# Conditional channel mixing, top-2 routed LoRA projection and residual add

A Trainium2 kernel in raw Bass, and a series of changes to it. Each change is traced through the code, then its result is given.

The kernel processes 64 batch items as 32 pairs, two items to the 128 partitions, with two slots for the pair buffers and the loops in hand-synchronised engine programs. The tensor engine mixes channels with a block-diagonal `w_pair`, which also transposes, then projects onto 1160 columns held in three PSUM banks. Each fp32 operand of the projection and of the expert product is split into a high and a low float32r part by the scalar and vector engines, and three products of these parts are summed. The vector engine picks two of eight experts, scales the low-rank part, and adds the finished sums to `res`, where gpsimd has placed `x` plus bias. Counting semaphores order the engines, and also conflicting accesses of one engine to a buffer, apart from the tensor engine's accumulating matmuls.

## The reference

~~~python
import numpy as np
import jax
import jax.numpy as jnp
def _softmax(x, axis=-1):
    return jax.nn.softmax(x, axis=axis)
def _gelu(x):
    return jax.nn.gelu(x, approximate=True)
def _silu(x):
    return jax.nn.silu(x)
def _sigmoid(x):
    return jax.nn.sigmoid(x)
def _layernorm(x, axis=-1, eps=1e-05):
    m = jnp.mean(x, axis=axis, keepdims=True)
    v = jnp.var(x, axis=axis, keepdims=True)
    return (x - m) / jnp.sqrt(v + eps)
def _scatter_add(tgt, idx, src, axis=0):
    return tgt.at[idx].add(src)
def _segment_sum(src, seg, n):
    return jax.ops.segment_sum(src, seg, n)
kernel_name = 'mk_adaln_ffn_d1_seqx_r4_e3015e'
def setup_inputs(seed: int=0):
    np.random.seed(seed)
    _w = jnp.asarray
    def _rec_inputs():
        import jax
        import jax.numpy as jnp
        _rk = jax.random.key(seed)
        x = -7.109e-05 + 0.9999 * jax.random.normal(jax.random.fold_in(_rk, 1), (64, 64, 1024), jnp.float32)
        _lenS = 64 - jax.random.randint(jax.random.fold_in(_rk, 7), (64,), 0, max(1, 64 // 4) + 1, jnp.int32)
        _lenS2 = 64 - jax.random.randint(jax.random.fold_in(_rk, 8), (64,), 0, max(1, 64 // 4) + 1, jnp.int32)
        itok_B_0_15 = jax.random.randint(jax.random.fold_in(_rk, 11), (64,), 0, 16, jnp.int32)
        return (x, itok_B_0_15)
    x, itok_B_0_15 = _rec_inputs()
    def _L0_cond_setup():
        import jax, jax.numpy as jnp
        import numpy as np
        NUM_CONDITIONS = 16
        IN_CH = 64
        OUT_CH = 64
        B = 64
        T = 1024
        key = jax.random.key(seed)
        k_x, k_w, k_c = jax.random.split(key, 3)
        x = jax.random.normal(k_x, (B, IN_CH, T), dtype=jnp.float32)
        bound = float(np.sqrt(6.0 / IN_CH))
        weights = jax.random.uniform(k_w, (NUM_CONDITIONS, IN_CH, OUT_CH), dtype=jnp.float32, minval=-bound, maxval=bound)
        condition = jax.random.randint(k_c, (B,), 0, NUM_CONDITIONS, dtype=jnp.int64)
        return {'x': x, 'weights': weights, 'condition': condition}
    _L0_cond_all = _L0_cond_setup()
    _L0_cond_in = {k: v for k, v in _L0_cond_all.items() if k in ('weights',)}
    del _L0_cond_all
    def _L0_ffn_setup():
        import jax, jax.numpy as jnp
        import numpy as np
        B, S, D_IN, D_OUT = (2, 512, 1024, 1024)
        E, K, R = (8, 2, 16)
        SCALING = 32.0 / 16.0
        key = jax.random.key(seed)
        ks = jax.random.split(key, 6)
        x = jax.random.normal(ks[0], (B, S, D_IN), dtype=jnp.float32)
        gate_w = jax.random.normal(ks[1], (E, D_IN), dtype=jnp.float32) * 0.02
        base_w = jax.random.normal(ks[2], (D_OUT, D_IN), dtype=jnp.float32) * 0.02
        base_b = jax.random.normal(ks[3], (D_OUT,), dtype=jnp.float32) * 0.02
        lora_A = jax.random.normal(ks[4], (E, R, D_IN), dtype=jnp.float32) * 0.02
        lora_B = jax.random.normal(ks[5], (E, D_OUT, R), dtype=jnp.float32) * 0.02
        return {'x': x, 'gate_w': gate_w, 'base_w': base_w, 'base_b': base_b, 'lora_A': lora_A, 'lora_B': lora_B}
    _L0_ffn_all = _L0_ffn_setup()
    _L0_ffn_in = {k: v for k, v in _L0_ffn_all.items() if k in ('gate_w', 'base_w', 'base_b', 'lora_A', 'lora_B')}
    del _L0_ffn_all
    return {'x': x, 'itok_B_0_15': itok_B_0_15, 'L0_cond_weights': _L0_cond_in['weights'], 'L0_ffn_gate_w': _L0_ffn_in['gate_w'], 'L0_ffn_base_w': _L0_ffn_in['base_w'], 'L0_ffn_base_b': _L0_ffn_in['base_b'], 'L0_ffn_lora_A': _L0_ffn_in['lora_A'], 'L0_ffn_lora_B': _L0_ffn_in['lora_B']}
def reference(x, itok_B_0_15, L0_cond_weights, L0_ffn_gate_w, L0_ffn_base_w, L0_ffn_base_b, L0_ffn_lora_A, L0_ffn_lora_B):
    import jax
    import jax.numpy as jnp
    def _L0_cond_ref(x, weights, condition):
        import jax, jax.numpy as jnp
        import numpy as np
        NUM_CONDITIONS = 16
        IN_CH = 64
        OUT_CH = 64
        B = 64
        T = 1024
        W = weights[condition]
        return jnp.einsum('bct,bcd->bdt', x, W)
    def _L0_ffn_ref(x, gate_w, base_w, base_b, lora_A, lora_B):
        import jax, jax.numpy as jnp
        import numpy as np
        B, S, D_IN, D_OUT = (2, 512, 1024, 1024)
        E, K, R = (8, 2, 16)
        SCALING = 32.0 / 16.0
        gate_logits = jnp.einsum('bsd,ed->bse', x, gate_w)
        weights, selected = jax.lax.top_k(gate_logits, K)
        weights = jax.nn.softmax(weights.astype(jnp.float32), axis=2).astype(x.dtype)
        result = jnp.einsum('bsd,od->bso', x, base_w) + base_b
        w_full = jnp.sum(jax.nn.one_hot(selected, E, dtype=x.dtype) * weights[..., None], axis=2)
        low = jnp.einsum('bsd,erd->ebsr', x, lora_A)
        lora_out = jnp.einsum('ebsr,eor,bse->bso', low, lora_B, w_full)
        result = result + SCALING * lora_out
        return result
    x = x + _L0_ffn_ref(_L0_cond_ref(x, L0_cond_weights, itok_B_0_15), L0_ffn_gate_w, L0_ffn_base_w, L0_ffn_base_b, L0_ffn_lora_A, L0_ffn_lora_B)
    return x
_drawn_inputs = setup_inputs
def setup_inputs(seed=0):
    import zlib
    import numpy as np
    out = dict(_drawn_inputs(seed))
    spreads = {}
    factors = {'L0_ffn_base_b': 4.057}
    for name, (base, spread) in spreads.items():
        noise = np.random.default_rng([zlib.crc32(name.encode()), seed]).standard_normal(out[name].shape)
        drawn = base * np.exp(spread * noise) if base else spread * noise
        out[name] = jnp.asarray(drawn.astype(out[name].dtype))
    for name, factor in factors.items():
        out[name] = (out[name] * factor).astype(out[name].dtype)
    return out
~~~

## The kernel

This version passes the check below.

~~~python
from contextlib import ExitStack
import concourse.bass as bass
from concourse import mybir
ALU = mybir.AluOpType
ACT = mybir.ActivationFunctionType
F32 = mybir.dt.float32
F32R = mybir.dt.float32r
I32 = mybir.dt.int32
U32 = mybir.dt.uint32
AX_X = mybir.AxisListType.X
P = 128
TOP_K = 2
SCALING = 32.0 / 16.0
def adaln_ffn_kernel(
    nc: bass.Bass,
    x: bass.AP,
    condition: bass.AP,
    cond_w: bass.AP,
    proj_w: bass.AP,
    lora_b: bass.AP,
    base_b: bass.AP,
    out: bass.AP,
):
    B, CH, T = x.shape
    O = out.shape[2]
    ER = lora_b.shape[0]
    N = proj_w.shape[1]
    NE = N - O - ER
    RANK = ER // NE
    KT = T // P
    CONDITIONS = cond_w.shape[1] // CH
    PAIRS = B * CH // P
    HALF_K = KT // 2
    assert 2 * CH == P and ER == P and KT % 2 == 0 and PAIRS % 2 == 0 and O % 8 == 0
    BW = (N + 2) // 3 + (N + 2) // 3 % 2
    BANKS = [(0, BW), (BW, 2 * BW), (2 * BW, N)]
    TAIL = O - 2 * BW
    RANKS = (TAIL, TAIL + ER)
    GATES = (TAIL + ER, TAIL + ER + NE)
    STAGES = 4
    x_pairs = x.rearrange("(n two) c t -> n (two c) t", two=2)
    out_pairs = out.rearrange("(n two) c o -> n (two c) o", two=2)
    with ExitStack() as ctx:
        def sb(name, shape, dt):
            return ctx.enter_context(nc.sbuf_tensor(name, shape, dt))
        def sem(name):
            return ctx.enter_context(nc.semaphore(name))
        w_raw = sb("w_raw", [P, STAGES, N], F32)
        w_hi = sb("w_hi", [P, KT, N], F32R)
        w_lo = sb("w_lo", [P, KT, N], F32R)
        lb_raw = sb("lb_raw", [P, O], F32)
        lb_hi = sb("lb_hi", [P, O], F32R)
        lb_lo = sb("lb_lo", [P, O], F32R)
        bias = sb("bias", [P, O], F32)
        cw = sb("cw", [P, cond_w.shape[1]], F32)
        cond_sb = sb("cond_sb", [1, B], I32)
        ident = sb("ident", [P, P], F32)
        earlier = sb("earlier", [P, NE, NE], F32)
        x_sb = sb("x_sb", [P, 2, T], F32)
        w_pair = sb("w_pair", [P, 2, P], F32)
        y_hi = sb("y_hi", [P, 2, KT, P], F32R)
        y_lo = sb("y_lo", [P, 2, KT, P], F32R)
        res = sb("res", [P, 2, O], F32)
        logits_sb = sb("logits_sb", [P, NE], F32)
        top = sb("top", [P, 1], F32)
        below = sb("below", [P, NE], F32)
        exps = sb("exps", [P, NE], F32)
        greater = sb("greater", [P, NE, NE], F32)
        ties = sb("ties", [P, NE, NE], F32)
        rank = sb("rank", [P, NE], F32)
        chosen = sb("chosen", [P, NE], F32)
        sum_exps = sb("sum_exps", [P, 1], F32)
        scale = sb("scale", [P, 1], F32)
        gate = sb("gate", [P, NE], F32)
        low = sb("low", [P, ER], F32)
        lowT_hi = sb("lowT_hi", [P, P], F32R)
        lowT_lo = sb("lowT_lo", [P, P], F32R)
        acc = ctx.enter_context(nc.psum_tensor("acc", [P, 2, 3, 512], F32))
        mixed = ctx.enter_context(nc.psum_tensor("mixed", [P, 2, 512], F32))
        cond_in = sem("cond_in")
        cw_in = sem("cw_in")
        w_in = [sem(f"w_in{i}") for i in range(STAGES)]
        lb_in = sem("lb_in")
        bias_in = sem("bias_in")
        w_hi_ready = sem("w_hi_ready")
        w_ready = sem("w_ready")
        lb_hi_ready = sem("lb_hi_ready")
        lb_ready = sem("lb_ready")
        w_pair_zero = sem("w_pair_zero")
        ident_zero = sem("ident_zero")
        consts_ready = sem("consts_ready")
        x_in = [sem("x_in0"), sem("x_in1")]
        stored = [sem("stored0"), sem("stored1")]
        sel_ready = sem("sel_ready")
        mix_done = sem("mix_done")
        y_hi_ready = sem("y_hi_ready")
        y_ready = sem("y_ready")
        proj_done = sem("proj_done")
        logits_ready = sem("logits_ready")
        top_ready = sem("top_ready")
        below_ready = sem("below_ready")
        exp_ready = sem("exp_ready")
        compared = sem("compared")
        ties_ready = sem("ties_ready")
        ahead_ready = sem("ahead_ready")
        rank_ready = sem("rank_ready")
        chosen_ready = sem("chosen_ready")
        sum_exps_ready = sem("sum_exps_ready")
        scale_ready = sem("scale_ready")
        gate_ready = sem("gate_ready")
        low_ready = sem("low_ready")
        lowT_done = sem("lowT_done")
        lowT_hi_ready = sem("lowT_hi_ready")
        lowT_ready = sem("lowT_ready")
        lora_done = sem("lora_done")
        sum_ready = sem("sum_ready")
        res_ready = sem("res_ready")
        block = ctx.enter_context(nc.Block())
        LOOPS = (PAIRS - 4) // 2
        @block.sync
        def _(sp):
            sp.dma_start(cond_sb[:, :], condition).then_inc(cond_in, 16)
            for half in range(2):
                sp.dma_start(cw[half * CH:(half + 1) * CH, :], cond_w).then_inc(cw_in, 16)
            def load_x(j, c):
                sp.dma_start(x_sb[:, c % 2, :], x_pairs[2 * j + c]).then_inc(x_in[c % 2], 16)
            load_x(0, 0)
            for k in range(KT):
                if k >= STAGES:
                    sp.wait_ge(w_hi_ready, k - STAGES + 1)
                    sp.wait_ge(w_ready, k - STAGES + 1)
                sp.dma_start(w_raw[:, k % STAGES, :], proj_w[k * P:(k + 1) * P, :]).then_inc(w_in[k % STAGES], 16)
                if k == 2:
                    load_x(0, 1)
            sp.dma_start(bias[:, :], base_b.partition_broadcast(P)).then_inc(bias_in, 16)
            sp.dma_start(lb_raw[:, :], lora_b).then_inc(lb_in, 16)
            def step(j, c, first=False, last=False):
                s = 2 * j + c
                if not last:
                    mixed_halves = 2 * s + 2 if type(j) is int else sp.snap(2 * s + 2)
                    sp.wait_ge(sum_ready, s + 1)
                    sp.wait_ge(mix_done, mixed_halves)
                    load_x(j, c + 2)
                if not first:
                    store(j, c - 1)
            def store(j, c):
                sp.wait_ge(res_ready, 2 * j + c + 1)
                sp.dma_start(out_pairs[2 * j + c], res[:, c % 2, :]).then_inc(stored[c % 2], 16)
            step(0, 0, first=True)
            step(0, 1)
            with sp.Fori(0, LOOPS) as j:
                for u in (2, 3):
                    step(j, u)
            for s in (PAIRS - 2, PAIRS - 1):
                step(0, s, last=True)
            last = PAIRS - 1
            sp.wait_ge(res_ready, PAIRS)
            sp.dma_start(out_pairs[last, :, 0:BW], res[:, last % 2, 0:BW]).then_inc(stored[last % 2], 16)
            sp.dma_start(out_pairs[last, :, 2 * BW:O], res[:, last % 2, 2 * BW:O]).then_inc(stored[last % 2], 16)
            sp.wait_ge(res_ready, PAIRS + 1)
            sp.dma_start(out_pairs[last, :, BW:2 * BW], res[:, last % 2, BW:2 * BW]).then_inc(stored[last % 2], 16)
            sp.wait_ge(stored[0], 16 * (PAIRS // 2))
            sp.wait_ge(stored[1], 16 * (PAIRS // 2 + 2))
        @block.gpsimd
        def _(pool):
            nc.gpsimd.memset(w_pair[:, :, :], 0.0).then_inc(w_pair_zero, 1)
            nc.gpsimd.memset(ident[:, :], 0.0).then_inc(ident_zero, 1)
            nc.gpsimd.memset(earlier[:, :, :], 0.0).then_inc(ident_zero, 1)
            pool.wait_ge(ident_zero, 2)
            for e in range(1, NE):
                nc.gpsimd.memset(earlier[:, e, 0:e], 1.0).then_inc(consts_ready, 1)
            nc.gpsimd.affine_select(out=ident[:, :], in_=ident[:, :], compare_op=ALU.not_equal, fill=1.0, base=0,
                                    pattern=[[-1, P]], channel_multiplier=1).then_inc(consts_ready, 1)
            def select(j, c):
                if c >= 2:
                    pool.wait_ge(mix_done, 2 * (2 * j + c) - 2)
                pool.wait_ge(sum_ready, 2 * j + c - 1) if c >= 2 else pool.wait_ge(consts_ready, NE)
                for b in range(2):
                    if b == 1 or c == 1:
                        pool.wait_ge(sel_ready, 2 * (2 * j + c) + b)
                    half = slice(b * CH, (b + 1) * CH)
                    cond = pool.value_load(cond_sb[0:1, bass.ds(4 * j + 2 * c + b, 1)], min_val=0,
                                           max_val=CONDITIONS - 1)
                    nc.gpsimd.tensor_copy(w_pair[half, c % 2, half], cw[half, bass.ds(cond * CH, CH)]) \
                        .then_inc(sel_ready, 1)
            def add_bias(j, c):
                if c >= 2:
                    pool.wait_ge(stored[c % 2], 16 * (j + c // 2))
                pool.wait_ge(x_in[c % 2], 16 * (j + c // 2 + 1))
                pool.wait_ge(sel_ready, 2 * min(PAIRS, 2 * j + c + 2) if type(j) is int else 2 * (2 * j + c + 2))
                nc.gpsimd.tensor_tensor(res[:, c % 2, :], x_sb[:, c % 2, :], bias[:, :], ALU.add).then_inc(sum_ready, 1)
            pool.wait_ge(cond_in, 16)
            pool.wait_ge(cw_in, 32)
            pool.wait_ge(w_pair_zero, 1)
            select(0, 0)
            select(0, 1)
            pool.wait_ge(bias_in, 16)
            add_bias(0, 0)
            select(0, 2)
            add_bias(0, 1)
            select(0, 3)
            with pool.Fori(0, LOOPS) as j:
                for u in (2, 3):
                    add_bias(j, u)
                    select(j, u + 2)
            add_bias(0, PAIRS - 2)
            add_bias(0, PAIRS - 1)
        @block.scalar
        def _(act):
            def y_high(j, c, h):
                if c >= 2:
                    act.wait_ge(proj_done, 2 * j + c - 1)
                act.wait_ge(mix_done, 2 * (2 * j + c) + h + 1)
                nc.scalar.copy(y_hi[:, c % 2, h * HALF_K:(h + 1) * HALF_K, :],
                               mixed[:, h, :].rearrange("p (k m) -> p k m", m=P)).then_inc(y_hi_ready, 1)
            def gate_exp(j, c):
                act.wait_ge(below_ready, 2 * j + c + 1)
                nc.scalar.activation(exps[:, :], below[:, :], ACT.Exp).then_inc(exp_ready, 1)
            def lowT_high(j, c):
                act.wait_ge(lowT_done, 2 * j + c + 1)
                if c >= 1:
                    act.wait_ge(lora_done, 2 * j + c)
                nc.scalar.copy(lowT_hi[:, :], mixed[:, 0, 0:P]).then_inc(lowT_hi_ready, 1)
            for k in range(KT):
                if k == 0:
                    y_high(0, 0, 0)
                if k == 1:
                    y_high(0, 0, 1)
                act.wait_ge(w_in[k % STAGES], 16 * (k // STAGES + 1))
                nc.scalar.copy(w_hi[:, k, :], w_raw[:, k % STAGES, :]).then_inc(w_hi_ready, 1)
            act.wait_ge(lb_in, 16)
            nc.scalar.copy(lb_hi[:, :], lb_raw[:, :]).then_inc(lb_hi_ready, 1)
            def step(j, c, first=False, last=False):
                if not first:
                    gate_exp(j, c - 1)
                    lowT_high(j, c - 1)
                if not last:
                    y_high(j, c + 1, 0)
                    y_high(j, c + 1, 1)
            step(0, 0, first=True)
            step(0, 1)
            with act.Fori(0, LOOPS) as j:
                for u in (2, 3):
                    step(j, u)
            step(0, PAIRS - 2)
            step(0, PAIRS - 1, last=True)
            gate_exp(0, PAIRS - 1)
            lowT_high(0, PAIRS - 1)
        @block.vector
        def _(dve):
            def y_low(j, c, h):
                dve.wait_ge(y_hi_ready, 2 * (2 * j + c) + h + 1)
                ks = slice(h * HALF_K, (h + 1) * HALF_K)
                nc.vector.tensor_tensor(y_lo[:, c % 2, ks, :], mixed[:, h, :].rearrange("p (k m) -> p k m", m=P),
                                        y_hi[:, c % 2, ks, :].bitcast(F32), ALU.subtract).then_inc(y_ready, 1)
            def gating(j, c):
                n = 2 * j + c + 1
                logits = logits_sb[:, :]
                here = logits.unsqueeze(2).broadcast_to([P, NE, NE])
                other = logits.unsqueeze(1).broadcast_to([P, NE, NE])
                dve.wait_ge(proj_done, n)
                nc.vector.tensor_copy(logits_sb[:, :], acc[:, c % 2, 2, GATES[0]:GATES[1]]).then_inc(logits_ready, 1)
                dve.wait_ge(logits_ready, n)
                nc.vector.reduce_max(top[:, :], logits, AX_X).then_inc(top_ready, 1)
                nc.vector.tensor_tensor(ties[:, :, :], other, here, ALU.is_equal).then_inc(compared, 1)
                dve.wait_ge(top_ready, n)
                nc.vector.tensor_scalar(below[:, :], logits, top[:, :], None, ALU.subtract).then_inc(below_ready, 1)
                nc.vector.tensor_tensor(greater[:, :, :], other, here, ALU.is_gt).then_inc(compared, 1)
                dve.wait_ge(compared, 2 * n)
                nc.vector.tensor_tensor(ties[:, :, :], ties[:, :, :], earlier[:, :, :], ALU.mult) \
                    .then_inc(ties_ready, 1)
                dve.wait_ge(ties_ready, n)
                nc.vector.tensor_tensor(greater[:, :, :], greater[:, :, :], ties[:, :, :], ALU.add) \
                    .then_inc(ahead_ready, 1)
                dve.wait_ge(ahead_ready, n)
                nc.vector.reduce_sum(rank[:, :], greater[:, :, :], AX_X).then_inc(rank_ready, 1)
                dve.wait_ge(rank_ready, n)
                dve.wait_ge(exp_ready, n)
                nc.vector.scalar_tensor_tensor(out=chosen[:, :], in0=rank[:, :], scalar=float(TOP_K), in1=exps[:, :],
                                               op0=ALU.is_lt, op1=ALU.mult).then_inc(chosen_ready, 1)
                dve.wait_ge(chosen_ready, n)
                nc.vector.reduce_sum(sum_exps[:, :], chosen[:, :], AX_X).then_inc(sum_exps_ready, 1)
                dve.wait_ge(sum_exps_ready, n)
                nc.vector.reciprocal(scale[:, :], sum_exps[:, :]).then_inc(scale_ready, 1)
                dve.wait_ge(scale_ready, n)
                nc.vector.tensor_scalar(gate[:, :], chosen[:, :], scale[:, :], SCALING, ALU.mult, ALU.mult) \
                    .then_inc(gate_ready, 1)
                dve.wait_ge(gate_ready, n)
                if c >= 1:
                    dve.wait_ge(lowT_done, n - 1)
                nc.vector.tensor_tensor(low[:, :].rearrange("p (e r) -> p e r", r=RANK),
                                        acc[:, c % 2, 2, RANKS[0]:RANKS[1]].rearrange("p (e r) -> p e r", r=RANK),
                                        gate[:, :].unsqueeze(2).broadcast_to([P, NE, RANK]), ALU.mult) \
                    .then_inc(low_ready, 1)
            def lowT_low(j, c):
                n = 2 * j + c + 1
                dve.wait_ge(lowT_hi_ready, n)
                nc.vector.tensor_tensor(lowT_lo[:, :], mixed[:, 0, 0:P], lowT_hi[:, :].bitcast(F32), ALU.subtract) \
                    .then_inc(lowT_ready, 1)
            def finish(j, c):
                n = 2 * j + c + 1
                dve.wait_ge(lora_done, n)
                dve.wait_ge(sum_ready, n)
                add_bank(c, slice(0, 2))
                add_bank(c, 2).then_inc(res_ready, 1)
            def add_bank(c, b):
                if type(b) is slice:
                    part = res[:, c % 2, 0:2 * BW].rearrange("p (b m) -> p b m", b=2)
                    return nc.vector.tensor_tensor(part, acc[:, c % 2, b, 0:BW], part, ALU.add)
                lo, hi = BANKS[b][0], min(BANKS[b][1], O)
                part = res[:, c % 2, lo:hi]
                return nc.vector.tensor_tensor(part, acc[:, c % 2, b, 0:hi - lo], part, ALU.add)
            for k in range(KT):
                if k == 0:
                    y_low(0, 0, 0)
                if k == 1:
                    y_low(0, 0, 1)
                dve.wait_ge(w_hi_ready, k + 1)
                nc.vector.tensor_tensor(w_lo[:, k, :], w_raw[:, k % STAGES, :], w_hi[:, k, :].bitcast(F32),
                                        ALU.subtract).then_inc(w_ready, 1)
            dve.wait_ge(lb_hi_ready, 1)
            nc.vector.tensor_tensor(lb_lo[:, :], lb_raw[:, :], lb_hi[:, :].bitcast(F32), ALU.subtract) \
                .then_inc(lb_ready, 1)
            dve.wait_ge(consts_ready, NE)
            def step(j, c, first=False, last=False):
                if not first:
                    gating(j, c - 1)
                    lowT_low(j, c - 1)
                if not last:
                    y_low(j, c + 1, 0)
                    y_low(j, c + 1, 1)
                if not first:
                    finish(j, c - 1)
            step(0, 0, first=True)
            step(0, 1)
            with dve.Fori(0, LOOPS) as j:
                for u in (2, 3):
                    step(j, u)
            step(0, PAIRS - 2)
            step(0, PAIRS - 1, last=True)
            gating(0, PAIRS - 1)
            lowT_low(0, PAIRS - 1)
            dve.wait_ge(lora_done, PAIRS)
            dve.wait_ge(sum_ready, PAIRS)
            add_bank(PAIRS - 1, 2)
            add_bank(PAIRS - 1, 0).then_inc(res_ready, 1)
            dve.wait_ge(lora_done, PAIRS + 1)
            add_bank(PAIRS - 1, 1).then_inc(res_ready, 1)
        @block.tensor
        def _(pe):
            PRODUCTS = [(y_hi, w_hi), (y_hi, w_lo), (y_lo, w_hi)]
            def project(c, k, b, product):
                y_part, w_part = PRODUCTS[product]
                lo, hi = BANKS[b]
                return nc.tensor.matmul(acc[:, c % 2, b, 0:hi - lo], y_part[:, c % 2, k, :], w_part[:, k, lo:hi],
                                        start=(k == 0 and product == 0), stop=(k == KT - 1 and product == 2))
            def mix(j, c, h):
                pair = 2 * j + c
                if h == 0:
                    pe.wait_ge(x_in[c % 2], 16 * (j + c // 2 + 1))
                    pe.wait_ge(sel_ready, 2 * pair + 2)
                for k in range(HALF_K):
                    t = (h * HALF_K + k) * P
                    last = nc.tensor.matmul(mixed[:, h, k * P:(k + 1) * P], x_sb[:, c % 2, t:t + P],
                                            w_pair[:, c % 2, :], start=True, stop=True)
                last.then_inc(mix_done, 1)
            def transpose_low(j, c):
                pe.wait_ge(low_ready, 2 * j + c + 1)
                nc.tensor.transpose(mixed[:, 0, 0:P], low[:, :], ident[:, :]).then_inc(lowT_done, 1)
            def experts(c, b):
                lo, hi = BANKS[b][0], min(BANKS[b][1], O)
                for low_part, lb_part in ((lowT_hi, lb_hi), (lowT_hi, lb_lo), (lowT_lo, lb_hi)):
                    last = nc.tensor.matmul(acc[:, c % 2, b, 0:hi - lo], low_part[:, :], lb_part[:, lo:hi],
                                            start=False, stop=(low_part is lowT_lo), skip_group_check=True)
                return last
            def first_step():
                for k in range(KT):
                    if k % HALF_K == 0:
                        pe.wait_ge(y_hi_ready, k // HALF_K + 1)
                    pe.wait_ge(w_hi_ready, k + 1)
                    for b in range(3):
                        project(0, k, b, 0)
                    pe.wait_ge(w_ready, k + 1)
                    for b in range(3):
                        project(0, k, b, 1)
                    if k % HALF_K == 0:
                        pe.wait_ge(y_ready, k // HALF_K + 1)
                    for b in range(3):
                        done = project(0, k, b, 2)
                    if k == 4:
                        mix(0, 1, 0)
                    if k == 5:
                        mix(0, 1, 1)
                done.then_inc(proj_done, 1)
            def step(j, c):
                s = 2 * j + c
                if c >= 2:
                    pe.wait_ge(res_ready, s - 1)
                for k in range(KT):
                    if k % HALF_K == 0:
                        pe.wait_ge(y_ready, 2 * s + k // HALF_K + 1)
                    for product in range(3):
                        for b in range(3):
                            done = project(c, k, b, product)
                    if k == 2:
                        transpose_low(j, c - 1)
                    if k == 3:
                        pe.wait_ge(lowT_ready, s)
                        mix(j, c + 1, 0)
                    if k == 4:
                        mix(j, c + 1, 1)
                    if k == 5:
                        for b in range(3):
                            last = experts(c - 1, b)
                        last.then_inc(lora_done, 1)
                done.then_inc(proj_done, 1)
            def last_step(c):
                pe.wait_ge(res_ready, c - 1)
                pe.wait_ge(y_ready, 2 * c + 2)
                for b in (2, 0, 1):
                    for k in range(KT):
                        for product in range(3):
                            done = project(c, k, b, product)
                        if b == 2 and k == 5:
                            transpose_low(0, c - 1)
                    if b == 2:
                        done.then_inc(proj_done, 1)
                        pe.wait_ge(lowT_ready, c)
                        for before in range(3):
                            last = experts(c - 1, before)
                        last.then_inc(lora_done, 1)
                    if b == 0:
                        transpose_low(0, c)
                        pe.wait_ge(lowT_ready, c + 1)
                        experts(c, 2)
                        experts(c, 0).then_inc(lora_done, 1)
                    if b == 1:
                        experts(c, 1).then_inc(lora_done, 1)
            pe.wait_ge(consts_ready, NE)
            mix(0, 0, 0)
            mix(0, 0, 1)
            first_step()
            pe.wait_ge(lb_ready, 1)
            step(0, 1)
            with pe.Fori(0, LOOPS) as j:
                for u in (2, 3):
                    step(j, u)
            step(0, PAIRS - 2)
            last_step(PAIRS - 1)
def kernel(**inputs):
    import numpy as np
    import concourse.bacc as bacc
    from concourse.bass_utils import run_bass_kernel_spmd
    x = np.ascontiguousarray(inputs["x"])
    lora_a = np.asarray(inputs["L0_ffn_lora_A"])
    E, R, T = lora_a.shape
    base_w = np.asarray(inputs["L0_ffn_base_w"])
    cond_w = np.asarray(inputs["L0_cond_weights"])
    arrays = {
        "x": x,
        "condition": np.ascontiguousarray(inputs["itok_B_0_15"]).reshape(1, -1),
        "cond_w": np.ascontiguousarray(cond_w.transpose(1, 0, 2)).reshape(cond_w.shape[1], -1),
        "proj_w": np.ascontiguousarray(np.concatenate(
            [base_w, lora_a.reshape(E * R, T), np.asarray(inputs["L0_ffn_gate_w"])]).T),
        "lora_b": np.ascontiguousarray(np.asarray(inputs["L0_ffn_lora_B"]).transpose(0, 2, 1)).reshape(E * R, -1),
        "base_b": np.ascontiguousarray(inputs["L0_ffn_base_b"]),
    }
    nc = bacc.Bacc("TRN2", target_bir_lowering=False, num_devices=1)
    args = [nc.dram_tensor(f"in_{name}", a.shape, mybir.dt.from_np(a.dtype), kind="ExternalInput").ap()
            for name, a in arrays.items()]
    shape = (x.shape[0], x.shape[1], base_w.shape[0])
    out = nc.dram_tensor("out", shape, mybir.dt.float32, kind="ExternalOutput").ap()
    adaln_ffn_kernel(nc, *args, out)
    r = run_bass_kernel_spmd(nc, [{f"in_{name}": a for name, a in arrays.items()}], core_ids=[0])
    return r.results[0]["out"]
~~~

## The check

Each version is built for the chip and then run in the instruction-level simulator with its race detector on. The run must end, and the outputs must be finite and agree with the reference within bounds. A version can fail by a data race (a PSUM bank conflict among them), a semaphore race, a deadlock, NaN or inf, wrong values, a read of memory that it has not written, or a refusal by the build. The simulator fills memory that was never written with NaN and refuses most reads of bytes that still belong to an earlier tile.

## Change 1, to the kernel above

~~~diff
--- before.py
+++ after.py
@@ -228,8 +228,6 @@
                     y_high(0, 0, 1)
                 act.wait_ge(w_in[k % STAGES], 16 * (k // STAGES + 1))
                 nc.scalar.copy(w_hi[:, k, :], w_raw[:, k % STAGES, :]).then_inc(w_hi_ready, 1)
-            act.wait_ge(lb_in, 16)
-            nc.scalar.copy(lb_hi[:, :], lb_raw[:, :]).then_inc(lb_hi_ready, 1)
             def step(j, c, first=False, last=False):
                 if not first:
                     gate_exp(j, c - 1)
@@ -238,6 +236,8 @@
                     y_high(j, c + 1, 0)
                     y_high(j, c + 1, 1)
             step(0, 0, first=True)
+            act.wait_ge(lb_in, 16)
+            nc.scalar.copy(lb_hi[:, :], lb_raw[:, :]).then_inc(lb_hi_ready, 1)
             step(0, 1)
             with act.Fori(0, LOOPS) as j:
                 for u in (2, 3):
@@ -318,10 +318,6 @@
                 dve.wait_ge(w_hi_ready, k + 1)
                 nc.vector.tensor_tensor(w_lo[:, k, :], w_raw[:, k % STAGES, :], w_hi[:, k, :].bitcast(F32),
                                         ALU.subtract).then_inc(w_ready, 1)
-            dve.wait_ge(lb_hi_ready, 1)
-            nc.vector.tensor_tensor(lb_lo[:, :], lb_raw[:, :], lb_hi[:, :].bitcast(F32), ALU.subtract) \
-                .then_inc(lb_ready, 1)
-            dve.wait_ge(consts_ready, NE)
             def step(j, c, first=False, last=False):
                 if not first:
                     gating(j, c - 1)
@@ -332,6 +328,10 @@
                 if not first:
                     finish(j, c - 1)
             step(0, 0, first=True)
+            dve.wait_ge(lb_hi_ready, 1)
+            nc.vector.tensor_tensor(lb_lo[:, :], lb_raw[:, :], lb_hi[:, :].bitcast(F32), ALU.subtract) \
+                .then_inc(lb_ready, 1)
+            dve.wait_ge(consts_ready, NE)
             step(0, 1)
             with dve.Fori(0, LOOPS) as j:
                 for u in (2, 3):
@@ -423,17 +423,18 @@
                             done = project(c, k, b, product)
                         if b == 2 and k == 5:
                             transpose_low(0, c - 1)
+                        if b == 1 and k == 0:
+                            transpose_low(0, c)
+                        if b == 1 and k == 4:
+                            pe.wait_ge(lowT_ready, c + 1)
+                            experts(c, 2)
+                            experts(c, 0).then_inc(lora_done, 1)
                     if b == 2:
                         done.then_inc(proj_done, 1)
                         pe.wait_ge(lowT_ready, c)
                         for before in range(3):
                             last = experts(c - 1, before)
                         last.then_inc(lora_done, 1)
-                    if b == 0:
-                        transpose_low(0, c)
-                        pe.wait_ge(lowT_ready, c + 1)
-                        experts(c, 2)
-                        experts(c, 0).then_inc(lora_done, 1)
                     if b == 1:
                         experts(c, 1).then_inc(lora_done, 1)
             pe.wait_ge(consts_ready, NE)
~~~

The change moves the `lb_hi` and `lb_lo` splits after `step(0, 0)` on their engines, and moves the last pair's `transpose_low` and first two `experts` calls into `last_step`'s bank 1 loop. Two things are to be checked: whether `experts(c, 2)` and `experts(c, 0)` add onto finished sums while bank 1 accumulates, and whether the wait on `lb_ready` can be met before `step(0, 1)`.

In `last_step`, `for b in (2, 0, 1)` issues all 24 `project` matmuls of bank 2 and then 24 of bank 0 before bank 1 begins. The Trainium skill's PSUM page states that matmuls complete in program order and that a starting matmul clears written bits only in its own 2 KiB bank. Each `acc[:, c % 2, b, :]` is one such bank, so at `k == 4` of bank 1 the calls with `start=False` add onto complete sums. Their operands come from `transpose_low(0, c)`, whose `low_ready` 32 needs `proj_done` 32, raised after bank 2. `lora_done` still runs 31, 32, 33.

On the scalar engine, `step(0, 0, first=True)` waits only for `mix_done` 3 and 4. These come from `mix(0, 1, 0)` and `mix(0, 1, 1)` at `k == 4` and `k == 5` of `first_step`, ahead of `pe.wait_ge(lb_ready, 1)`. `y_hi_ready` therefore reaches 4, both `y_low` calls run, `lb_hi_ready` reaches 1, and the subtraction raises `lb_ready` to 1. The first `experts` reads stand behind that wait.

Verdict: it passes the check.

Result: the version passed the check.

## Change 2, to the kernel above

~~~diff
--- before.py
+++ after.py
@@ -130,7 +130,7 @@
                     sp.wait_ge(w_hi_ready, k - STAGES + 1)
                     sp.wait_ge(w_ready, k - STAGES + 1)
                 sp.dma_start(w_raw[:, k % STAGES, :], proj_w[k * P:(k + 1) * P, :]).then_inc(w_in[k % STAGES], 16)
-                if k == 2:
+                if k == 0:
                     load_x(0, 1)
             sp.dma_start(bias[:, :], base_b.partition_broadcast(P)).then_inc(bias_in, 16)
             sp.dma_start(lb_raw[:, :], lora_b).then_inc(lb_in, 16)
~~~

The change issues `load_x(0, 1)` after the first `proj_w` slice's load instead of after the third. Two things are to be checked: whether `x_sb[:, 1, :]` is free at the earlier point and its readers still wait on `x_in[1]` at the right count, and whether the `w_raw` loads keep their slots and `w_in` counts under the new issue order.

`x_sb[:, 1, :]` has no writer or reader before `load_x(0, 1)`, and the sync engine executes no wait before either issue point, since its first is at `k == 4`. The load is the first DMA on `x_in[1]` and brings it to 16. `mix(0, 1, 0)` and `add_bias(0, 1)` both wait for `16 * (0 + 0 + 1)`, which is 16. The slot's next load, `load_x(0, 3)`, comes from `step(0, 1)` after `sum_ready` 2 and `mix_done` 4, when both readers have finished. The slot is free and the counts fit.

Each `w_raw` load still names slot `k % STAGES` and raises `w_in[k % STAGES]`, so slot 0 takes `k` 0 and 4, with counts 16 and 32. The scalar engine waits for `16 * (k // STAGES + 1)`, the same two numbers. Reuse at `k == 4` waits for `w_hi_ready` 1 and `w_ready` 1, so both readers of `k` 0 are done. The moved load touches neither `w_raw` nor any `w_in`, and with a separate semaphore per slot its completion order against the slices is immaterial.

Verdict: it passes the check.

Result: the version passed the check.

## Change 3, on top of change 2

~~~diff
--- before.py
+++ after.py
@@ -153,14 +153,9 @@
                     step(j, u)
             for s in (PAIRS - 2, PAIRS - 1):
                 step(0, s, last=True)
-            last = PAIRS - 1
-            sp.wait_ge(res_ready, PAIRS)
-            sp.dma_start(out_pairs[last, :, 0:BW], res[:, last % 2, 0:BW]).then_inc(stored[last % 2], 16)
-            sp.dma_start(out_pairs[last, :, 2 * BW:O], res[:, last % 2, 2 * BW:O]).then_inc(stored[last % 2], 16)
-            sp.wait_ge(res_ready, PAIRS + 1)
-            sp.dma_start(out_pairs[last, :, BW:2 * BW], res[:, last % 2, BW:2 * BW]).then_inc(stored[last % 2], 16)
-            sp.wait_ge(stored[0], 16 * (PAIRS // 2))
-            sp.wait_ge(stored[1], 16 * (PAIRS // 2 + 2))
+            store(0, PAIRS - 1)
+            for i in range(2):
+                sp.wait_ge(stored[i], 16 * (PAIRS // 2))
         @block.gpsimd
         def _(pool):
             nc.gpsimd.memset(w_pair[:, :, :], 0.0).then_inc(w_pair_zero, 1)
~~~

The change replaces the last pair's three partial stores with one `store(0, PAIRS - 1)` and makes both final `stored` waits `16 * (PAIRS // 2)`. Two things are to be checked: whether the `res_ready` count that `store` waits for covers every `add_bank` write to the last pair's `res` slot, and whether the final `stored` counts match the DMAs issued on each semaphore.

`store(0, PAIRS - 1)` waits for `res_ready` 32. `finish` runs for pairs 0 to 30 and gives 31 increments. For pair 31, `add_bank(PAIRS - 1, 0)` follows bank 2 and gives the 32nd; `add_bank(PAIRS - 1, 1)` gives the 33rd. The wait therefore covers columns 0 to 387 and 776 to 1023 of `res[:, 1, :]`, yet the store reads all 1024.

The missing columns, 388 to 775, are written by the vector engine only after `lora_done` 33. In `last_step` that count follows all 24 bank 1 `project` matmuls and `experts(c, 1)`, while `lora_done` 32 came before them. So the store can be issued first, and the bank 1 add then writes `res` under a DMA still free to read it. The vector engine's latest order against this slot's stores is through `sum_ready` 32, whose `add_bias` waited for `stored[1]` 240, the 15 earlier stores of that slot.

The final counts do match: 16 stores on each semaphore make 256, equal to `16 * (PAIRS // 2)`. They hold the sync engine, not the vector write, so `res` is raced and those columns can leave without the projection.

Verdict: it fails with a data race.

Result: the version failed with a data race.

~~~text
RaceCondition: Single-core race (core 0)
WRITE(res) without proper synchronization with prior op READ(res) that updates stored1 to 256, but this WRITE only waited on stored1 >= 240. The prior op is SDMA packets on HWDGE queue of SP (qSPDynamicHW) engines 0,1,2,3,4,5,6,7,8,9,10,11,12,13,14,15 (#76 on engine 0).
Prior Instruction I-141 :  SP DMACopy wait:S[res_ready]>=32 out=[dt.float32@out_set+4063232:[[1024, 128], [1, 1024]]] in=[dt.float32@res_set+1024:[[2048, 128], [1, 1024]]] queue=qSPDynamicHW mode=Copy oob_is_err=True cce_op=AluOpType.bypass single_packet=False ant_dge_precooked=True  update:S[stored1]+=16
[cut]
~~~
